# Two-layer network with state-space, attention, MoE, WKV and feed-forward stages

A Trainium2 kernel in Tile, and a series of changes to it. Each change is traced through the code, then its result is given.

The kernel keeps the token array `self.x` in SBUF and runs two layers over it: the state-space, cross-attention and MoE stages, then the WKV, grouped-query and routed feed-forward stages. Each piece of work is a Python generator, and `Plan.play` resumes the generator with the smallest modelled begin time, then rank, then count, so the order in which instructions are written comes from that choice. A generator yields the marks it waits for, the PSUM banks it needs, and hints such as `Plan.ROOM`, which makes its rank 1000 plus its rank modulo 1000. In `layer1` seven PSUM banks are handed out by `take` and `give`, and the pool `work2` holds the tagged SBUF tiles, where `shared`, with its weights from `moe_rest`, and the feed-forward streams have the tags `"hT"`, `"a"` and `"aT"` in common. Inside the emitted program, tracked accesses and slot releases order the engines.

## The inputs

The reference program's inputs, by name, type and shape:

~~~text
x: float32 [64, 64, 256]
ctx_512: float32 [64, 64, 64]
L0_attn_norm_scale: float32 [256]
L0_attn_in_proj_w: float32 [256, 1284]
L0_attn_conv_weight: float32 [4, 512]
L0_attn_conv_bias: float32 [512]
L0_attn_A_log: float32 [4]
L0_attn_dt_bias: float32 [4]
L0_attn_D: float32 [512]
L0_attn_out_proj_w: float32 [512, 256]
L0_xattn_Wq: float32 [2048, 256]
L0_xattn_w_kc_q: float32 [16, 128, 192]
L0_xattn_w_kc_kv: float32 [16, 128, 64]
L0_xattn_W_qr: float32 [16, 192, 64]
L0_xattn_W_kr: float32 [16, 64, 64]
L0_xattn_Wo: float32 [256, 2048]
L0_ffn_Wr: float32 [256, 7]
L0_ffn_br: float32 [7]
L0_ffn_gate_bias: float32 [7]
L0_ffn_Wup: float32 [7, 256, 256]
L0_ffn_bup: float32 [7, 256]
L0_ffn_Wgate: float32 [7, 256, 256]
L0_ffn_bgate: float32 [7, 256]
L0_ffn_Wdown: float32 [7, 256, 256]
L0_ffn_bdown: float32 [7, 256]
L0_ffn_Wsu: float32 [256, 256]
L0_ffn_bsu: float32 [256]
L0_ffn_Wsg: float32 [256, 256]
L0_ffn_bsg: float32 [256]
L0_ffn_Wsd: float32 [256, 256]
L0_ffn_bsd: float32 [256]
L1_attn_time_decay: float32 [256]
L1_attn_time_first: float32 [256]
L1_attn_time_mix_key: float32 [1, 1, 256]
L1_attn_time_mix_value: float32 [1, 1, 256]
L1_attn_time_mix_receptance: float32 [1, 1, 256]
L1_attn_Wk: float32 [256, 256]
L1_attn_Wv: float32 [256, 256]
L1_attn_Wr: float32 [256, 256]
L1_attn_Wo: float32 [256, 256]
L1_ffn_gate_w: float32 [64, 256]
L1_ffn_mask_up_w: float32 [8, 256, 8]
L1_ffn_gate_proj_w: float32 [8, 176, 256]
L1_ffn_up_proj_w: float32 [8, 176, 256]
L1_ffn_down_proj_w: float32 [8, 256, 176]
L1_ffn_inv_map: int32 [8, 8]
~~~

## The kernel

This version passes the check below. Parts that the changes do not touch are left out, as marked.

~~~python
import concourse.bass as bass
import concourse.tile as tile
from concourse import mybir
F32 = mybir.dt.float32
I32 = mybir.dt.int32
AF = mybir.ActivationFunctionType
ALU = mybir.AluOpType
AX = mybir.AxisListType
PSUM = bass.MemoryType.PSUM
P = 128
D = 256
TB = 512
NT = TB // P
S = 64
NB = TB // S
HB = NB // 2
HT = TB // 2
WKV_LEAD = 14
GQA_LEAD = 9
LEAD = 3
NBLK = 8
NH = 2 * NBLK
LN_EPS = 1e-5
RMS_EPS = 1e-6
BIG = 1e30
NEG = -1e38
ET = 256
SLOTS = NBLK * TB
ET_PER_E = NBLK * TB // ET
MAXT = (2 * NBLK * TB + 7 * (ET - 1)) // ET
ROWS = 7 * SLOTS + 8 * ET
HW = 272
PACK = 6 * D + 4
def bc(ap, axis, n):
    ap = ap.unsqueeze(axis)
    shape = list(ap.shape)
    shape[axis] = n
    return ap.to_broadcast(shape)
class Engine:
    def __init__(self, plan, name, engine):
        self.plan, self.name, self.real = plan, name, engine
    def __getattr__(self, op):
        do = getattr(self.real, op)
        if op in ("engine", "value_load"):
            return do
        def issue(*a, **k):
            self.plan.enter(self.name, op, a, k)
            return do(*a, **k)
        return issue
class Plan:
    ROOM, SOON, LAST = "room", "soon", 1000
    COST = dict(vector=(100, 1.17), scalar=(250, 0.75), gpsimd=(300, 1.75), sync=(380, 0))
    AFTER = dict(tensor=250, vector=150, scalar=150, gpsimd=200, sync=100)
    def __init__(self, nc):
        self.real = nc
        for e in ("tensor", "vector", "scalar", "gpsimd", "sync"):
            setattr(self, e, Engine(self, e, getattr(nc, e)))
        self.free = {e: 0.0 for e in ("tensor", "vector", "scalar", "gpsimd", "sync")}
        self.use, self.rings, self.marks = {}, {}, {}
        self.banks, self.bank_of, self.first_at = [], {}, {}
        self.table, self.now, self.end, self.end_dma = None, 0.0, 0.0, 0.0
        self.first, self.moved = None, 0.0
    @staticmethod
    def aps(values):
        for x in values:
            if hasattr(x, "shape") and hasattr(x, "tensor"):
                yield x
    @staticmethod
    def region(ap):
        if not isinstance(ap.offset, int):
            return 0, 1 << 60
        return ap.offset, ap.offset + sum(s * (n - 1) for s, n in list(ap.ap)[1:]) + 1
    @staticmethod
    def columns(ap):
        n = 1
        for k in list(ap.shape)[1:]:
            n *= int(k)
        return n
# ... lines 79 to 92 left out
    def enter(self, engine, op, a, kw):
# ... lines 94 to 99 left out
        for x in ins:
            lo, hi = self.region(x)
            for r in self.use.get(x.name, ()):
                if r[0] < hi and lo < r[1]:
                    start = max(start, r[2] + self.AFTER[engine])
        name = out.name
        if name not in self.use:
            self.use[name] = []
            t = out.tensor
            if getattr(t, "tag_meta", None) is not None:
                ring = self.rings.setdefault(t.tag, [])
                n = t.tag_meta.bufs
                if len(ring) >= n:
                    start = max([start] + [max(r[2], r[3]) + self.AFTER[engine] for r in self.use.get(ring[-n], ())])
                ring.append(name)
        lo, hi = self.region(out)
        for r in self.use[name]:
            if r[0] < hi and lo < r[1]:
                start = max(start, (r[3] if r[4] == engine else max(r[2], r[3])))
        t = self.cost(engine, op, out, ins, a)
        if engine == "scalar" and len(a) > 2 and a[2] in (AF.Exp, AF.Silu):
            if self.table != a[2]:
                start += 1283
                self.table = a[2]
        self.free[engine] = self.issued = start + t
        if self.first is None and engine != "sync":
            self.first = engine
        end = start + t + (170 if engine == "tensor" else 0)
        if "dma" in op:
            n = min(self.columns(x) * int(x.shape[0]) for x in aps)
            self.moved = max(self.moved, end) + 4 * n / 260
            end = self.moved + 2000
        self.use[name] = [r for r in self.use[name] if not (lo <= r[0] and r[1] <= hi)] + [[lo, hi, end, end, engine]]
        for x in ins:
            lo, hi = self.region(x)
            for r in self.use.get(x.name, ()):
                if r[0] < hi and lo < r[1]:
                    r[3] = max(r[3], end)
        if engine == "sync":
            self.end_dma = max(self.end_dma, end)
        else:
            self.end = max(self.end, end)
    def mark(self, *key):
        self.marks[key] = max(self.end, self.end_dma, self.now)
    def take(self):
        return self.banks.pop(0)[1]
    def give(self, *tiles):
        for t in tiles:
            self.banks.append((max(max(u[2], u[3]) for u in self.use[t.name]), self.bank_of.pop(t.name)))
        self.banks.sort()
    def spawn(self, stream, at=0.0, rank=None, n=0):
        self.count += 1
        self.queue.append((at, self.rank if rank is None else rank, self.count, stream, n))
    @staticmethod
    def place(stream):
        while stream.gi_yieldfrom is not None:
            stream = stream.gi_yieldfrom
        return stream.gi_code, stream.gi_frame.f_lineno
    def begin(self, item):
        at, rank, count, stream, n = item
        if n:
            at = max(at, self.banks[n - 1][0])
        return max(at, self.free.get(self.first_at.get(self.place(stream)), 0.0)), rank, count
    def play(self, streams, fillers=()):
        self.queue, self.held, self.count = [], [], 0
        for rank, x in streams:
            self.spawn(x, 0.0, rank)
        waiting = {}
        for x in fillers:
            self.spawn(x, 0.0, self.LAST)
            waiting[id(x)] = x
        while self.held or any(id(x[3]) not in waiting for x in self.queue):
            ready = [x for x in self.queue if x[4] <= len(self.banks)]
            if not ready:
                raise RuntimeError(f"streams wait for {[(h[1], h[4]) for h in self.held][:8]}")
            item = min(ready, key=self.begin)
            self.queue.remove(item)
            at, self.rank, _, stream, n = item
            waiting.pop(id(stream), None)
            place = self.place(stream)
            self.now, self.end, self.end_dma, self.first = at, 0.0, 0.0, None
            for want in stream:
                want = list(want or ())
                n = sum(m for m in want if isinstance(m, int))
                rank = self.rank % self.LAST + (self.LAST if self.ROOM in want else 0)
                done = self.issued if self.SOON in want else self.end or self.end_dma or self.now
                self.held.append((done, [m for m in want if isinstance(m, tuple)], stream, rank, n))
                break
            self.first_at[place] = self.first
            held, self.held = sorted(self.held, key=lambda h: h[0]), []
            for at, want, stream, rank, n in held:
                if all(m in self.marks for m in want):
                    self.spawn(stream, max([at] + [self.marks[m] for m in want]), rank, n)
                else:
                    self.held.append((at, want, stream, rank, n))
        return list(waiting.values())
class Net:
    def __init__(self, tc, io):
        self.tc, self.io = tc, io
        self.nc = self.plan = Plan(tc.nc)
        self.give = self.plan.give
        self.wpools = {}
    def pool(self, name, side, bufs=1):
        return self.tc.alloc_tile_pool(name=name, bufs=bufs, side=side, reuse_waits="tile")
    def load(self, out, in_):
        self.nc.sync.dma_start(out, in_)
    def setup(self):
        nc, io = self.nc, self.io
        self.cp = self.tc.alloc_tile_pool(name="const", bufs=1, side="left")
        self.x = self.cp.tile([P, NBLK * NT, D], F32, name="x_sb")
        xv = io["x"].rearrange("b s d -> (b s) d").rearrange("(n p) d -> p n d", p=P)
        self.load(self.x[:, 0:NT], xv[:, 0:NT])
        self.ident = self.cp.tile([P, P], F32, name="ident")
        self.load(self.ident, io["c_ident"])
        self.mhalf = self.cp.tile([P, NT], F32, name="mhalf")
        nc.gpsimd.memset(self.mhalf, -0.5)
        self.left = self.cp.tile([P, NBLK, 2, NT], I32, name="left")
        self.xv = xv
    def load_rest_of_x(self):
        for b in range(1, NBLK):
            if b > 1:
                yield [("prep", 3)]
            self.load(self.x[:, b * NT:(b + 1) * NT], self.xv[:, b * NT:(b + 1) * NT])
            self.plan.mark("x", b)
            yield
    def mm(self, shape, name):
        i = self.plan.take()
        t = self.pp.tile(shape, F32, tag=f"bank{i}", bufs=1, name=name)
        self.plan.bank_of[t.name] = i
        return t
    def open_psum(self, n):
        self.plan.banks = [(0.0, i) for i in range(n)]
        self.pp = self.tc.alloc_tile_pool(name="psum", bufs=1, space=PSUM, reuse_waits="tile")
    def norm(self, wk, n0, nt, tag, f):
        nc = self.nc
        st = wk.tile([P, nt, 6], F32, tag=tag + "_st", bufs=1, name=tag + "_st")
        mv = f["mv"] = wk.tile([P, nt, 2], F32, tag=tag + "_mv", bufs=2, name=tag + "_mv")
        for t in range(nt):
            nc.vector.bn_stats(st[:, t], self.x[:, n0 + t])
            nc.vector.bn_aggr(mv[:, t], st[:, t])
        rs = f["rs"] = wk.tile([P, nt], F32, tag=tag + "_rs", bufs=2, name=tag + "_rs")
        nc.vector.tensor_scalar(rs, mv[:, :, 1], LN_EPS, None, ALU.add)
        yield
        nc.gpsimd.tensor_tensor(rs, rs, self.mhalf[:, 0:nt], ALU.pow)
        yield
        f["nm"] = self.neg_mean_times(wk, mv, rs, tag + "_nm")
        yield
    def neg_mean_times(self, wk, mv, rs, tag="ln_nm"):
        nm = wk.tile(list(rs.shape), F32, tag=tag, bufs=2, name=tag)
        self.nc.vector.scalar_tensor_tensor(nm, mv[:, :, 0], -1.0, rs, ALU.mult, ALU.mult)
        return nm
    def normed(self, wk, n0, nt, rs, nm, tag):
        h = wk.tile([P, nt, D], F32, tag=tag, bufs=1, name=tag)
        for t in range(nt):
            self.nc.scalar.activation(h[:, t], self.x[:, n0 + t], AF.Identity, bias=nm[:, t:t + 1], scale=rs[:, t:t + 1])
        return h
    def turned(self, h, name):
        ps = self.mm([P, 2, HT], name)
        for c in range(2):
            for t in range(2):
                self.nc.tensor.transpose(ps[:, c, t * P:(t + 1) * P], h[:, t, c * P:(c + 1) * P], self.ident)
        return ps
    def add_to_x(self, n, ps):
        self.nc.vector.tensor_add(self.x[:, n], self.x[:, n], ps)
    def w_ssm(self, side):
# ... lines 265 to 267 left out
        w["in"] = wp.tile([P, 2, 1284], F32, name="w_in")
        self.load(w["in"], io["L0_attn_in_proj_w"].rearrange("(c p) n -> p c n", p=P))
        vec = wp.tile([P, 26], F32, name="ssm_vec")
        self.load(vec, io["ssm_vec"])
        w["ns"], w["cw"], w["cb"], w["D"] = vec[:, 0:2], vec[:, 2:18].rearrange("p (k c) -> p k c", k=4), vec[:, 18:22], vec[:, 22:26]
        w["U"] = wp.tile([P, P], F32, name="ssm_U")
        self.load(w["U"], io["c_U"])
        w["L"] = wp.tile([P, P], F32, name="ssm_L")
        self.load(w["L"], io["c_L"])
        w["dtb"] = wp.tile([P, 4], F32, name="ssm_dtb")
        self.load(w["dtb"], io["L0_attn_dt_bias"].partition_broadcast(P))
        w["A"] = wp.tile([P, 4], F32, name="ssm_A")
        self.load(w["A"], io["L0_attn_A_log"].partition_broadcast(P))
        w["out"] = wp.tile([P, 4, D], F32, name="ssm_out")
# ... lines 282 to 287 left out
    def softplus(self, wk, dt, raw):
        nc = self.nc
        def t(n):
            return wk.tile(list(raw.shape), F32, tag="sp_" + n, bufs=1, name="sp_" + n)
# ... lines 292 to 306 left out
    def ssm_front(self, wk, w, n, f):
# ... lines 308 to 310 left out
        def small(n, s=(P, 2), bufs=2):
            return wk.tile(list(s), F32, tag="sf_" + n, bufs=bufs, name="sf_" + n)
# ... lines 313 to 332 left out
        hT = wk.tile([P, 2, HT], F32, tag="sf_hT", bufs=1, name="sf_hT")
        nc.scalar.copy(hT, ps)
        self.give(ps)
        xs = f["xs"] = wk.tile([P, 4, HT], F32, tag="sf_xs", bufs=2, name="sf_xs")
        sg = f["sg"] = wk.tile([P, 4, HT], F32, tag="sf_sg", bufs=2, name="sf_sg")
        f["g2"] = wk.tile([P, 4, HT], F32, tag="sf_g2", bufs=2, name="sf_g2")
        yield
        def proj(*cols):
            ps = self.mm([P, 2, HT], "proj")
            for i, col in enumerate(cols):
                for c in range(2):
                    te.matmul(ps[:, i], w["in"][:, c, col:col + P], hT[:, c], start=c == 0, stop=c == 1)
            return ps
        def conv(q):
# ... lines 347 to 350 left out
            a = [wk.tile([P, HB, S], F32, tag=f"sf_acc{i}", bufs=2, name=f"sf_acc{i}") for i in range(2)]
# ... lines 352 to 363 left out
        def gate(q):
            yield [1]
            pg = proj(q * P, (q + 1) * P)
            mark("gp", n, q)
            yield
            nc.scalar.activation(sg[:, q:q + 2], pg, AF.Silu)
            self.give(pg)
            yield self.after(("xs", n, q))
            for i in (q, q + 1):
                v.scalar_tensor_tensor(f["g2"][:, i], xs[:, i], w["D"][:, i:i + 1], sg[:, i], ALU.mult, ALU.mult)
            mark("g2", n, q)
# ... lines 375 to 388 left out
        def states():
            yield [1]
            ps = proj(1028, 1156)
            mark("bp", n)
            yield
            bct = f["bc"] = wk.tile([P, 2, HT], F32, tag="sf_bc", bufs=2, name="sf_bc")
            nc.scalar.copy(bct, ps)
            self.give(ps)
            mark("bc", n)
        yield from self.along(decays(), conv(0), conv(2), states(), gate(0), gate(2))
        yield self.after(("xs", n, 0), ("xs", n, 2), ("gp", n, 0), ("gp", n, 2), ("bp", n), ("la", n))
        mark("proj", n)
    def along(self, *streams):
        for x in streams:
            self.plan.spawn(x, self.plan.end)
        yield
    @staticmethod
    def after(*marks):
        return [m for m in marks if isinstance(m, int) or m[1] >= 0]
    def ssm_tile(self, wk, w, n, t, f):
# ... lines 409 to 411 left out
        ul = wk.tile([P, 4, P], F32, tag="ul", bufs=2, name="ul")
# ... lines 413 to 416 left out
        cbm = wk.tile([P, P], F32, tag="cbm", bufs=2, name="cbm")
# ... lines 418 to 423 left out
        m = wk.tile([P, 4, P], F32, tag="m", bufs=2, name="m")
# ... lines 425 to 433 left out
        xdt = wk.tile([P, 4, P], F32, tag="xdt", bufs=2, name="xdt")
# ... lines 435 to 441 left out
        y = wk.tile([P, 4, P], F32, tag="y", bufs=2, name="y")
# ... lines 443 to 454 left out
    def w_xattn(self, side):
# ... lines 456 to 458 left out
        w["q"] = wp.tile([P, 2, 16, S], F32, name="xa_q")
        w["vo"] = wp.tile([P, 8, D], F32, name="xa_vo")
        w["cos"] = wp.tile([P, S], F32, name="xa_cos")
        self.load(w["cos"], self.io["c_cos"])
        w["sin"] = wp.tile([P, S], F32, name="xa_sin")
        self.load(w["sin"], self.io["c_sin"])
        w["kv"] = []
        for i in range(2):
            t = wp.tile([P, HB, P], F32, name=f"xa_kv{i}")
# ... lines 468 to 470 left out
    def prep_xattn(self, wk, w, g):
# ... lines 472 to 474 left out
        def get(tag, n):
            return wk.tile([P, n], F32, tag=tag, bufs=2, name="xp_" + tag)
# ... lines 477 to 521 left out
    def xattn_front(self, wk, w, n, f):
# ... lines 523 to 525 left out
        c2 = wk.tile([P, HB, S], F32, tag="c2", bufs=2, name="c2")
# ... lines 527 to 529 left out
        a = wk.tile([P, HB, S], F32, tag="kva", bufs=1, name="kva")
        b = wk.tile([P, HB, S], F32, tag="kvb", bufs=1, name="kvb")
# ... lines 532 to 546 left out
        kvT = f["kvT"] = wk.tile([P, HB, P], F32, tag="kvT", bufs=2, name="kvT")
# ... lines 548 to 555 left out
        hT = wk.tile([P, 2, HT], F32, tag="xn_hT", bufs=1, name="xn_hT")
# ... lines 557 to 559 left out
        qT = f["qT"] = wk.tile([P, 8, HT], F32, tag="qT", bufs=2, name="qT")
        yield
        def queries(k):
            yield [1]
            ps = self.mm([P, 2, HT], "q_ps")
            for i in range(2):
                hp = 2 * k + i
                for c in range(2):
                    te.matmul(ps[:, i], wq[:, c, hp * P:(hp + 1) * P], hT[:, c], start=c == 0, stop=c == 1)
            yield
            (nc.scalar.copy if k % 2 else v.tensor_copy)(qT[:, 2 * k:2 * k + 2], ps)
            self.give(ps)
            mark("q", n, k)
# ... lines 573 to 575 left out
    def xattn_tile(self, wk, w, n, t, f):
        nc, te, v, gp = self.nc, self.nc.tensor, self.nc.vector, self.nc.gpsimd
        yield self.after(("q", n, 0), ("q", n, 1), ("att", n - 1, t))
        p = wk.tile([P, 16, S], F32, tag="p", bufs=2, name="p")
        mx = wk.tile([P, 16], F32, tag="mx", bufs=2, name="mx")
# ... lines 581 to 595 left out
        sm = wk.tile([P, 16], F32, tag="sm", bufs=2, name="sm")
# ... lines 597 to 601 left out
        pT = wk.tile([P, 8, P], F32, tag="pT", bufs=2, name="pT")
# ... lines 603 to 612 left out
        cT = wk.tile([P, 8, P], F32, tag="ctxT", bufs=2, name="ctxT")
# ... lines 614 to 628 left out
    def w_moe(self, side):
# ... lines 630 to 632 left out
        w["r"] = wp.tile([P, 2, 7], F32, name="moe_r")
        self.load(w["r"], io["L0_ffn_Wr"].rearrange("(c p) e -> p c e", p=P))
        for n, src in (("br", "L0_ffn_br"), ("gb", "L0_ffn_gate_bias"), ("rank", "c_rank"), ("slot", "c_slot")):
            w[n] = wp.tile([P, 7], F32, name="moe_" + n)
            self.load(w[n], io[src].partition_broadcast(P))
        w["before"] = wp.tile([P, P], F32, name="moe_before")
        self.load(w["before"], io["c_before"])
        w["ones"] = wp.tile([P, P], F32, name="moe_ones")
        nc.gpsimd.memset(w["ones"], 1.0)
        w["thr"] = wp.tile([P, ET_PER_E], F32, name="moe_thr")
        self.load(w["thr"], io["c_thr"].partition_broadcast(P))
        w["num"] = wp.tile([1, MAXT], F32, name="moe_num")
        self.load(w["num"], io["c_num"].unsqueeze(0))
        w["h"] = [[wp.tile([P, NT, HW], F32, name=f"moe_h{i}{k}") for k in range(2)] for i in range(2)]
        for t in (t for two in w["h"] for t in two):
            nc.gpsimd.memset(t[:, :, D:], 0.0)
        w["oh"] = wp.tile([P, NBLK, 2, NT, 7], F32, name="moe_oh")
        w["at"] = wp.tile([P, NBLK, 2, NT], F32, name="moe_at")
        w["slots"] = wp.tile([P, NBLK, 2, NT], I32, name="moe_slots")
        w["hs"] = self.tc.dram_tile([ROWS, HW], F32, name="moe_hs")
        w["scatters"] = []
        w["zero"] = wp.tile([P, HW], F32, name="moe_zero")
        w["gap"] = wp.tile([1, 1], F32, name="moe_gap")
        w["run"] = [wp.tile([P, NT + 1, 7], F32, name=f"moe_run{i}") for i in range(2)]
        nc.gpsimd.memset(w["zero"], 0.0)
        w["total"] = w["zero"][:, 0:7]
        b, bs = wp.tile([8, D], F32, name="moe_b"), wp.tile([8, D], F32, name="moe_bs")
# ... lines 660 to 667 left out
    def moe_front(self, wk, w, b):
        nc, te, v, gp = self.nc, self.nc.tensor, self.nc.vector, self.nc.gpsimd
        def t(n, s, bufs=1):
            return wk.tile(s, F32, tag="mr_" + n, bufs=bufs, name="mr_" + n)
# ... lines 672 to 679 left out
        hT = wk.tile([P, 2, TB], F32, tag="mr_hT", bufs=1, name="mr_hT")
# ... lines 681 to 703 left out
        for k in range(2):
            v.tensor_reduce(s1, bg, AX.X, ALU.max)
            v.tensor_tensor(eq, bg, bc(s1, 2, 7), ALU.is_equal)
            v.tensor_mul(eq, eq, bc(w["rank"], 1, NT))
            v.tensor_reduce(s1, eq, AX.X, ALU.max)
            v.tensor_tensor(oh[:, k], eq, bc(s1, 2, 7), ALU.is_equal)
            if k == 0:
# ... lines 711 to 721 left out
        v.tensor_reduce(g2, sel, AX.X, ALU.add)
        v.tensor_tensor(mx, g2[:, 0], g2[:, 1], ALU.max)
        v.tensor_sub(g2, g2, bc(mx, 1, 2))
        yield
# ... lines 726 to 728 left out
        rk = self.mm([P, NT, 7], "rk")
        te.matmul(rk, w["before"], both, start=True, stop=False)
        te.matmul(rk, w["ones"], run[:, 0:NT], start=False, stop=True)
        yield
# ... lines 733 to 735 left out
        v.tensor_mul(sel, oh, bc(slot, 1, 2))
        at = w["at"][:, b]
        v.tensor_reduce(at, sel, AX.X, ALU.add)
        v.tensor_copy(w["slots"][:, b], at)
        v.tensor_add(s2, g2[:, 0], g2[:, 1])
        v.reciprocal(s2, s2)
        for k in range(2):
            v.tensor_mul(ha[k][:, :, D:D + 1].rearrange("p n o -> p (n o)"), g2[:, k], s2)
        yield [("zeros", 0), ("zeros", 1)]
        for k in range(2):
            for i in range(NT):
                yield
                self.moe_row(w, w["slots"][:, b, k, i:i + 1], ha[k][:, i])
        self.plan.mark("route", b)
    def moe_zeros(self, w, i):
        yield [("x", NBLK - 1)]
        for k in range(i * 8 * P, ROWS, 16 * P):
            self.load(w["hs"][k:k + 8 * P].rearrange("(p i) d -> p i d", i=8), bc(w["zero"], 1, 8))
            yield
        self.plan.mark("zeros", i)
    def moe_row(self, w, at, row):
        self.nc.gpsimd.memset(w["gap"], 0.0)
        s = self.nc.gpsimd.indirect_dma_start(w["hs"], bass.IndirectOffsetOnAxis(at, 0), row, None).ins
        self.tc.declare_no_dep(s, group="moe_rows", reason="slots differ")
        self.tc.add_to_no_dep_group("moe_rows", s)
        w["scatters"].append(s)
    def moe_tables(self, wk, w):
        nc, v = self.nc, self.nc.vector
        def t(n, s):
            return wk.tile(s, F32, tag="mt_" + n, bufs=1, name="mt_" + n)
# ... lines 766 to 780 left out
        w["tab"] = wk.tile([1, 2, MAXT], I32, tag="mt_int", bufs=1, name="mt_int")
# ... lines 782 to 786 left out
        v.tensor_reduce(left, of, AX.X, ALU.add)
        v.tensor_add(left, left, w["at"].rearrange("p b k t -> p (b k t)"))
        v.tensor_copy(self.left.rearrange("p b k t -> p (b k t)"), left)
    def moe_mat(self, m, k):
        return m[:, k * 2 * D:(k + 1) * 2 * D].rearrange("p (c n) -> p c n", c=2)
    def moe_tile(self, wk, w, j):
        nc, te, v = self.nc, self.nc.tensor, self.nc.vector
        yield self.after(("tables", 0), ("tile", j - 6))
        e = nc.sync.value_load(w["tab"][0:1, 0, j:j + 1], min_val=0, max_val=7)
        r = nc.sync.value_load(w["tab"][0:1, 1, j:j + 1], min_val=0, max_val=ROWS - ET)
        h = wk.tile([P, 2, HW], F32, tag="ht", bufs=6, name="ht")
        rd = nc.sync.dma_start(h, w["hs"][bass.ds(r, ET)].rearrange("(i p) d -> p i d", p=P)).ins
        for s in w["scatters"]:
            self.tc.add_manual_dep(rd, s.name, mybir.DependencyInfo(mybir.DependencyClass.Sync, mybir.DependencyReason.DATA), reason="rows in their slots")
        w["scatters"] = []
        m = wk.tile([P, PACK], F32, tag="pack", bufs=6, name="pack")
        b = wk.tile([P, D], F32, tag="bias", bufs=6, name="bias")
# ... lines 804 to 810 left out
        yield
        self.plan.mark("begun", j)
        hT = wk.tile([P, 2, ET], F32, tag="htT", bufs=3, name="htT")
        v.tensor_copy(hT, ps)
# ... lines 815 to 817 left out
        y = wk.tile([P, 2, D], F32, tag="y", bufs=3, name="y")
# ... lines 819 to 827 left out
    def expert(self, wk, m, hT, bufs, fills, mats=None, vec=None, uT=None, tag="gT"):
        nc, te = self.nc, self.nc.tensor
        room = [Plan.ROOM, 1] if fills else [1]
        mats = mats or [self.moe_mat(m, k) for k in range(3)]
        vec = m[:, 6 * D:6 * D + 4] if vec is None else vec
        pu = self.mm([P, 2, ET], "u_ps")
        for i in range(2):
# ... lines 835 to 837 left out
        if uT is None:
            uT = wk.tile([P, 2, ET], F32, tag="uT", bufs=bufs, name="uT")
# ... lines 840 to 848 left out
        gT = wk.tile([P, 2, ET], F32, tag=tag, bufs=bufs, name="gT")
# ... lines 850 to 856 left out
        for i in range(2):
            for c in range(2):
                te.matmul(ps[:, i], gT[:, c, i * P:(i + 1) * P], mats[2][:, c], start=c == 0, stop=c == 1)
        yield
        return ps
    def shared(self, wk, n, m, mats=None, vec=None):
        yield [Plan.ROOM]
        if m is not None and ("begun", 0) in self.plan.marks:
            return
        self.shared_left.remove(n)
        yield self.after(("rows", n // 2), ("shared", n - 2))
        b = wk.tile([P, 2, 2, HT], F32, tag="hT", bufs=2, name="sh_hT")
        hT, uT = b[:, 0], b[:, 1]
        self.load(hT, self.hTd[n // 2][:, :, (n % 2) * HT:(n % 2 + 1) * HT])
        yield [Plan.ROOM, 1]
        ps = yield from self.expert(wk, m, hT, 3, True, mats, vec, uT, "aT")
        self.nc.vector.tensor_add(self.x[:, 2 * n:2 * n + 2], self.x[:, 2 * n:2 * n + 2], ps)
        self.give(ps)
        self.plan.mark("shared", n)
    def moe_phase(self, wk, w):
        self.ys = self.tc.dram_tile([MAXT * ET, D], F32, name="moe_ys")
        pack = wk.tile([P, PACK], F32, tag="shared", bufs=1, name="moe_shared")
        self.load(pack, self.io["moe_pack"][7])
        def tables():
            yield self.after(("route", NBLK - 1), 1)
            self.moe_tables(wk, w)
            self.plan.mark("tables", 0)
        self.shared_left = list(range(NH))
        with self.tc.manual_schedule():
            self.plan.play([(0, self.moe_front(wk, w, NBLK - 1)), (0, tables())] + [(0, self.moe_tile(wk, w, j)) for j in range(MAXT)],
                           [self.shared(wk, n, pack) for n in range(8)])
    def moe_rest(self, wk):
        ug = wk.tile([P, 4 * D], F32, tag="a", bufs=2, name="sh_ug")
        self.load(ug, self.io["moe_pack"][7][:, 0:4 * D])
        dn = wk.tile([P, 2 * D + 4], F32, tag="a", bufs=2, name="sh_d")
        self.load(dn, self.io["moe_pack"][7][:, 4 * D:])
        mats = [m.rearrange("p (c n) -> p c n", c=2) for m in (ug[:, 0:2 * D], ug[:, 2 * D:4 * D], dn[:, 0:2 * D])]
        return [self.shared(wk, n, None, mats, dn[:, 2 * D:]) for n in self.shared_left]
    def moe_collect(self, b, k, i):
        self.nc.gpsimd.indirect_dma_start(self.x[:, b * NT + i], None, self.ys, bass.IndirectOffsetOnAxis(self.left[:, b, k, i:i + 1], 0),
                                          compute_op=ALU.add)
    def w_wkv(self, side):
# ... lines 899 to 901 left out
        for n in "kvro":
            w[n] = wp.tile([P, 2, D], F32, name="wkv_" + n)
            self.load(w[n], io["L1_attn_W" + n].rearrange("(c p) n -> p c n", p=P))
        vec = wp.tile([P, 10], F32, name="wkv_vec")
# ... lines 906 to 909 left out
        w["tdp"] = wp.tile([P, 2, HB, S + 1], F32, name="wkv_tdp")
# ... lines 911 to 915 left out
    def wkv_padded(self, wk, n, fill, bufs=1):
        t = wk.tile([P, 2 * HB, S + 1], F32, tag="wk_" + n, bufs=bufs, name="wk_" + n)
        self.nc.gpsimd.memset(t[:, :, 0:1], fill)
        return t
    def wkv_plain(self, wk, n, bufs=1):
        t = wk.tile([P, 2, HB * S], F32, tag="wk_" + n, bufs=bufs, name="wk_" + n)
        return t, t.rearrange("p c (b s) -> p (c b) s", s=S)
# ... lines 923 to 941 left out
        def mixed(j):
            t, tv = self.wkv_plain(wk, "mix", 2)
            for c in range(2):
                q = slice(c * HB, (c + 1) * HB)
                v.scalar_tensor_tensor(tv[:, q], d[:, q], w["m"][:, j, c:c + 1], prv[:, q], ALU.mult, ALU.add)
            return t
        def proj(n, t):
            ps = self.mm([P, 2, HB * S], "p" + n)
            for m in range(2):
                for c in range(2):
                    te.matmul(ps[:, m], w[n][:, c, m * P:(m + 1) * P], t[:, c], start=c == 0, stop=c == 1)
            return ps
        def seq(ps):
            return ps.rearrange("p c (b s) -> p (c b) s", s=S)
# ... lines 956 to 976 left out
    def wkv_scan(self, wk, w, n, f):
# ... lines 978 to 980 left out
        NQ = 2 * HB
        kp, vs, er = f["kp"], f["vs"], f["er"]
        k = kp[:, :, 1:]
        def flat(t):
            return t.rearrange("p q s -> p (q s)")
        mx = wk.tile([P, NQ, S + 1], F32, tag="wk_mx", bufs=1, name="wk_mx")
# ... lines 987 to 1012 left out
        den = wk.tile([P, NQ, S + 1], F32, tag="wk_den", bufs=1, name="wk_den")
# ... lines 1014 to 1021 left out
        num = wk.tile([P, NQ, S + 1], F32, tag="wk_num", bufs=1, name="wk_num")
# ... lines 1023 to 1040 left out
    def w_gqa(self, side):
# ... lines 1042 to 1044 left out
        w["mask"] = wp.tile([P, 2], F32, name="gqa_mask")
        self.load(w["mask"], io["c_kvmask"])
        w["c"] = wp.tile([P, NT, 4, 32], F32, name="gqa_c")
# ... lines 1048 to 1050 left out
        for i in range(3):
            t = wp.tile([P, 4, 4, 32], F32, name=f"gqa_q{i}")
            nc.gpsimd.memset(t, 0.0)
            w["q"].append(t)
        t = w["v"] = wp.tile([P, NB, 4, 2, 16], F32, name="gqa_v")
# ... lines 1056 to 1059 left out
    def gqa_front(self, wk, w, blk, f):
# ... lines 1061 to 1077 left out
        kb = f["kb"] = wk.tile([P, NB, 2, S], F32, tag="kb", bufs=1, name="kb")
# ... lines 1079 to 1082 left out
    def gqa_turned(self, wk, qa, tag):
        yield [1]
        pq = self.mm([P, 4, P], "pq")
        for g in range(4):
            self.nc.tensor.transpose(pq[:, g], qa[:, g].rearrange("p k c -> p (k c)"), self.ident)
        yield
        qT = wk.tile([P, 4, P], F32, tag=tag, bufs=2, name=tag)
        self.nc.scalar.copy(qT, pq)
        self.give(pq)
        yield [4]
        return qT
    def gqa_tile(self, wk, w, n, f):
# ... lines 1095 to 1122 left out
        pT = wk.tile([P, 4, 2, 4 * S], F32, tag="pT", bufs=2, name="pT")
# ... lines 1124 to 1133 left out
        oT = wk.tile([P, 4, P], F32, tag="oT", bufs=2, name="oT")
# ... lines 1135 to 1141 left out
        rc = wk.tile([P, 4, 8], F32, tag="rc", bufs=2, name="rc")
        v.reciprocal(rc, po[:, :, :, 8])
        at = wk.tile([P, D], F32, tag="at", bufs=2, name="at")
# ... lines 1145 to 1149 left out
    def w_ffn(self, side):
# ... lines 1151 to 1153 left out
        w["r"] = wp.tile([P, 2, S], F32, name="ffn_r")
        w["gu"] = wp.tile([P, 8, 2, 352], F32, name="ffn_gu")
        w["d"] = wp.tile([P, 11, D], F32, name="ffn_d")
        w["mgu"] = wp.tile([P, 2, 352], F32, name="ffn_mgu")
        w["soft"] = wp.tile([P, NT, 4, 32], F32, name="ffn_soft")
        nc.gpsimd.memset(w["soft"], 0.0)
        idx = wp.tile([S, 4, 2, 8], I32, name="ffn_idx")
        for q in range(2):
            self.load(idx[:, :, q], io["L1_ffn_inv_map"][4 * q:4 * q + 4].partition_broadcast(S))
        w["at"] = wp.tile([S, S], F32, name="ffn_at")
        neg = wp.tile([S, S], F32, name="ffn_neg")
        row = wp.tile([S, 1], F32, name="ffn_row")
        self.load(row, io["c_row"])
        v = nc.vector
        v.tensor_copy(w["at"], idx.rearrange("p i q s -> p (i q s)"))
        v.tensor_scalar(neg, w["at"], 0.0, float(S), ALU.is_lt, ALU.mult)
        v.tensor_add(w["at"], w["at"], neg)
        v.tensor_scalar(w["at"], w["at"], 0.0, S - 1.0, ALU.max, ALU.min)
        v.tensor_scalar(w["at"], w["at"], row, None, ALU.is_equal)
        return w
    def load_ffn(self, w):
        io = self.io
        self.load(w["r"], io["ffn_rT"].rearrange("(c p) e -> p c e", p=P))
        yield
        for g in range(8):
            self.load(w["gu"][:, g], io["ffn_guT"][g].rearrange("(c p) n -> p c n", p=P))
            yield
        self.load(w["d"], io["ffn_dT"].rearrange("(c p) n -> p c n", p=P))
        self.plan.mark("loads", 0)
    def prep_ffn(self, wk, w):
        yield [("loads", 0)]
        for q in range(2):
            mu = wk.tile([P, 4, 2, P], F32, tag="fr_h", bufs=1, name="ffn_mu")
            self.load(mu, self.io["ffn_mu"].rearrange("g (c p) n -> p g c n", p=P)[:, 4 * q:4 * q + 4])
            for i in range(4):
                yield [Plan.ROOM, 1] if i == 0 else [Plan.ROOM]
                if i == 0:
                    ps = self.mm([P, 352], "mgu_ps")
                for c in range(2):
                    self.nc.tensor.matmul(ps, mu[:, i, c], w["gu"][:, 4 * q + i, c], start=i + c == 0, stop=i + c == 4)
            yield
            self.nc.vector.tensor_copy(w["mgu"][:, q], ps)
            self.give(ps)
        self.plan.mark("masks", 0)
    def ffn_front(self, wk, w, i, n0, nt, f):
        nc, te, v, gp = self.nc, self.nc.tensor, self.nc.vector, self.nc.gpsimd
        def t(n, s, bufs=1, tag=None):
            return wk.tile(s, F32, tag="fr_" + (tag or n), bufs=bufs, name="fr_" + n)
        group, f["n0"] = i, n0
        yield self.after(("gqa", n0 + nt - 1), ("gqa", n0 + nt - 2), ("routed", i - 1), ("ffn", self.before(i)), ("masks", 0))
        yield from self.norm(wk, n0, nt, "fn", f)
        rs, nm = f["rs"], f["nm"]
        h = wk.tile([P, nt, D], F32, tag="fr_h", bufs=1, name="fr_h")
        for i in range(nt):
            gp.tensor_scalar(h[:, i], self.x[:, n0 + i], rs[:, i:i + 1], nm[:, i:i + 1], ALU.mult, ALU.add)
        yield
        hT = f["hT"] = wk.tile([P, 2, nt * P], F32, tag="hT", bufs=2, name="hT")
        for c in range(2):
# ... lines 1212 to 1215 left out
            yield
            (v.tensor_copy if c else nc.scalar.copy)(hT[:, c], ps)
            self.give(ps)
        yield [1]
# ... lines 1220 to 1224 left out
        s1, sc = t("s1", [P, nt]), t("sc", [P, nt, S], tag="A")
        v.tensor_reduce(s1, pl, AX.X, ALU.max)
        v.tensor_sub(sc, pl, bc(s1, 2, S))
        self.give(pl)
# ... lines 1229 to 1236 left out
        for i in range(nt):
            v.max(m8[:, i], sc[:, i])
            v.match_replace(rest[:, i], m8[:, i], sc[:, i], 0.0)
        v.tensor_sub(sc, sc, rest)
# ... lines 1241 to 1250 left out
        for i in range(nt):
            te.matmul(pf[:, i], weT[:, i * P:(i + 1) * P], w["at"], start=True, stop=True)
        yield
        fl, z = t("fl", [P, nt * 8, 8], tag="A"), t("z", [P, nt * 8, 8], tag="B")
# ... lines 1255 to 1260 left out
        v.tensor_add(fl, fl, z)
        v.tensor_reduce(mx, fl, AX.X, ALU.max)
        v.tensor_sub(fl, fl, bc(mx, 2, 8))
        yield
# ... lines 1265 to 1277 left out
        smT = f["smT"] = t("smT", [P, nt * P], 2)
        nc.scalar.copy(smT, pm)
        self.give(pm)
        self.plan.mark("routed", group)
    def ffn_tile(self, wk, w, group, n, f):
        nc, te, v = self.nc, self.nc.tensor, self.nc.vector
        yield self.after(("routed", group), ("ffn", n - 2)) + [("shared", n) for n in self.shared_left]
        t = n - f["n0"]
        tok = slice(t * P, (t + 1) * P)
        room = [Plan.ROOM]
        a = wk.tile([P, 8, 176], F32, tag="a", bufs=2, name="a")
        al = a.rearrange("p g n -> p (g n)")
        for q in range(2):
            pg = []
            for j in range(4):
                yield [Plan.ROOM, 1] + self.after(("held", n - 1))
                ps = self.mm([P, 352], "gu_ps")
                pg.append(ps)
                if 4 * q + j == 7:
                    self.plan.mark("held", n)
                for c in range(2):
                    te.matmul(ps, f["hT"][:, c, tok], w["gu"][:, 4 * q + j, c], start=c == 0, stop=False)
            for j in range(4):
                r = slice(32 * j, 32 * j + 32)
                te.matmul(pg[j], f["smT"][r, tok], w["mgu"][r, q], start=False, stop=True)
            yield
            for j in range(4):
                nc.scalar.activation(a[:, 4 * q + j], pg[j][:, 0:176], AF.Silu)
            yield
            for j in range(4):
                e, k = 4 * q + j, t * 8 + 2 * j + q
                v.scalar_tensor_tensor(a[:, e], a[:, e], f["sca"][:, k:k + 1], pg[j][:, 176:352], ALU.mult, ALU.mult)
            self.give(*pg)
        aT = []
        yield self.after(("summed", n - 1))
        for k0, k1 in ((0, 4), (4, 8), (8, 11)):
            yield [Plan.ROOM, Plan.SOON, 1]
            pa = self.mm([P, 4, P], "aT_ps")
            for k in range(k0, k1):
                te.transpose(pa[:, k - k0], al[:, k * P:(k + 1) * P], self.ident)
            b = wk.tile([P, 4, P], F32, tag="aT", bufs=3, name="aT")
            aT.append((k0, k1, pa, b))
        yield
        for k0, k1, pa, b in aT:
            (v.tensor_copy if k0 == 4 else nc.scalar.copy)(b[:, 0:k1 - k0], pa[:, 0:k1 - k0])
            self.give(pa)
        yield [Plan.ROOM]
        acc = self.pp.tile([P, D], F32, tag="acc", bufs=1, name="acc")
        for k0, k1, _, b in aT:
            for k in range(k0, k1):
                te.matmul(acc, b[:, k - k0], w["d"][:, k], start=k == 0, stop=k == 10)
        yield
        self.add_to_x(n, acc)
        self.plan.mark("summed", n)
        yield
        self.plan.mark("ffn", n)
        self.load(self.ov[:, n], self.x[:, n])
    def collect(self, n):
        yield self.after(("wkv", n - 4), ("collect", n - 1), ("shared", n))
        for k in range(2):
            for i in range(2):
                self.moe_collect(n // 2, k, 2 * (n % 2) + i)
                yield [Plan.SOON]
        self.plan.mark("collect", n)
    GROUPS = [(0, 2), (2, 2)] + [(n, NT) for n in range(NT, NBLK * NT, NT)]
    def before(self, i):
        return sum(self.GROUPS[i - 2]) - 1 if i > 1 else -1
    def layer1(self, wk, w_wkv, w_gqa, w_ffn):
        streams = [(0, x) for x in self.moe_rest(wk) + [self.load_ffn(w_ffn), self.prep_ffn(wk, w_ffn)]]
        fs = [{} for _ in range(NH + NBLK)]
        streams += [(n, self.collect(n)) for n in range(NH)]
        for n in range(NH):
            streams += [(n, self.wkv_front(wk, w_wkv, n, fs[n])), (n, self.wkv_scan(wk, w_wkv, n, fs[n]))]
        for b in range(NBLK):
            g = fs[NH + b]
            streams.append((2 * b, self.gqa_front(wk, w_gqa, b, g)))
            streams += [(2 * b + t // 2, self.gqa_tile(wk, w_gqa, NT * b + t, g)) for t in range(NT)]
        for i, (n0, nt) in enumerate(self.GROUPS):
            f = {}
            streams.append((n0 // 2, self.ffn_front(wk, w_ffn, i, n0, nt, f)))
            streams += [(n // 2, self.ffn_tile(wk, w_ffn, i, n, f)) for n in range(n0, n0 + nt)]
        with self.tc.manual_schedule():
            self.plan.play(streams)
    def layer0(self, wk, w_ssm, w_xattn, w_moe):
        streams = [(0, self.load_rest_of_x())] + [(0, self.prep_xattn(wk, w_xattn, g)) for g in range(4)]
        for n in range(NH):
            f, g = {}, {}
            streams.append((0, self.ssm_front(wk, w_ssm, n, f)))
            streams += [(0, self.ssm_tile(wk, w_ssm, n, t, f)) for t in range(2)]
            streams.append((0, self.xattn_front(wk, w_xattn, n, g)))
            streams += [(0, self.xattn_tile(wk, w_xattn, n, t, g)) for t in range(2)]
        streams += [(0, self.moe_front(wk, w_moe, b)) for b in range(NBLK - 1)] + [(0, self.moe_zeros(w_moe, i)) for i in range(2)]
        with self.tc.manual_schedule():
            self.plan.play(streams)
    def run(self):
        self.setup()
# ... lines 1374 to 1387 left out
        for p in (wk, w_moe["pool"], self.pp):
            p.release()
        w_ffn = self.w_ffn("left")
        self.open_psum(7)
        wk = self.pool("work2", "left")
        self.layer1(wk, w_wkv, w_gqa, w_ffn)
        for p in (wk, w_ffn["pool"], w_gqa["pool"], w_wkv["pool"], self.pp):
            p.release()
        self.cp.release()
def host_layout(inputs):
# ... lines 1398 to 1404 left out
    def cols(*vs):
        return np.ascontiguousarray(np.concatenate([v.reshape(-1, P) for v in vs]).T)
# ... lines 1407 to 1435 left out
    g["c_cos"], g["c_sin"] = np.tile(cos, (2, 1)), np.tile(sin, (2, 1))
# ... lines 1437 to 1445 left out
def kernel(**inputs):
# ... lines 1447 to 1450 left out
    for name, a in host_layout(inputs).items():
        arrays[f"in_{name}_dram"] = a
        io[name] = nc.dram_tensor(f"in_{name}_dram", a.shape, mybir.dt.from_np(a.dtype), kind="ExternalInput").ap()
    io["out"] = nc.dram_tensor("out_0_dram", (64, S, D), F32, kind="ExternalOutput").ap()
# ... lines 1455 to 1459 left out
~~~

## The check

Each version is built for the chip and then run in the instruction-level simulator with its race detector on. The run must end, and the outputs must be finite and agree with the reference within bounds. A version can fail by a data race (a PSUM bank conflict among them), a semaphore race, a deadlock, NaN or inf, wrong values, a read of memory that it has not written, or a refusal by the build. The simulator fills memory that was never written with NaN and refuses most reads of bytes that still belong to an earlier tile. Tile gives a tile its slot at its first write; tiles of one tag take their slots in the order in which the code first writes them, while other ready work may be reordered; a deadlock over slots is found when the kernel is built.

## Change 1, to the kernel above

~~~diff
--- before.py
+++ after.py
@@ -161,7 +161,7 @@
             at = max(at, self.banks[n - 1][0])
         return max(at, self.free.get(self.first_at.get(self.place(stream)), 0.0)), rank, count
     def play(self, streams, fillers=()):
-        self.queue, self.held, self.count = [], [], 0
+        self.queue, self.held, self.count, self.start = [], [], 0, min(self.free.values())
         for rank, x in streams:
             self.spawn(x, 0.0, rank)
         waiting = {}
@@ -1200,7 +1200,7 @@
         def t(n, s, bufs=1, tag=None):
             return wk.tile(s, F32, tag="fr_" + (tag or n), bufs=bufs, name="fr_" + n)
         group, f["n0"] = i, n0
-        yield self.after(("gqa", n0 + nt - 1), ("gqa", n0 + nt - 2), ("routed", i - 1), ("ffn", self.before(i)), ("masks", 0))
+        yield self.after(("gqa", n0 + nt - 1), ("gqa", n0 + nt - 2), ("routed", i - 1), ("ffn", self.before(i)), ("masks", 0)) + [("shared", n) for n in self.shared_left]
         yield from self.norm(wk, n0, nt, "fn", f)
         rs, nm = f["rs"], f["nm"]
         h = wk.tile([P, nt, D], F32, tag="fr_h", bufs=1, name="fr_h")
~~~

`play` now records `self.start`, which nothing else here reads, and `ffn_front` also waits for the mark `("shared", n)` of every n in `shared_left`. Two things are to be checked: whether `shared_left` still names all unfinished `shared` streams when each `ffn_front` first runs, and whether no `shared` stream waits, through marks, PSUM banks or slots of `"hT"`, on work behind an `ffn_front`.

`spawn` is not altered, so every stream that `layer1` hands to `play` starts through `self.spawn(x, 0.0, rank)` at time 0.0. `first_at` has no engine for the start of `ffn_front`, so `begin` yields 0.0 with rank `n0 // 2`, from 0 to 14. That first step issues nothing; it builds the list and yields. A `shared` stream's first step yields `[Plan.ROOM]`, which makes its rank 0 % 1000 + 1000 = 1000, and `self.shared_left.remove(n)` stands behind that yield. All nine `ffn_front` streams read the list before the first removal. `self.start` is stored and enters no comparison.

`shared` waits for `("rows", n // 2)`, `("shared", n - 2)` and banks one at a time through `[Plan.ROOM, 1]`. The marks printed in the ffn streams are "routed", "held", "summed" and "ffn", and `shared` asks for none of them. `ffn_front` takes banks and writes `"hT"` only after its wait, and `ffn_tile` takes banks and writes `"aT"` only after "routed". Until then at most one even and one odd `shared` stream are under way, two tiles for `bufs=2`. No `shared` stream waits on work behind an `ffn_front`, so no circle closes.

Verdict: it passes the check.

Result: the version passed the check.

## Change 2, to the kernel above

This one passes the check and is taken as given; a later change starts from it.

~~~diff
--- before.py
+++ after.py
@@ -149,7 +149,7 @@
         self.banks.sort()
     def spawn(self, stream, at=0.0, rank=None, n=0):
         self.count += 1
-        self.queue.append((at, self.rank if rank is None else rank, self.count, stream, n))
+        self.queue.append((max(at, self.start), self.rank if rank is None else rank, self.count, stream, n))
     @staticmethod
     def place(stream):
         while stream.gi_yieldfrom is not None:
@@ -161,7 +161,7 @@
             at = max(at, self.banks[n - 1][0])
         return max(at, self.free.get(self.first_at.get(self.place(stream)), 0.0)), rank, count
     def play(self, streams, fillers=()):
-        self.queue, self.held, self.count = [], [], 0
+        self.queue, self.held, self.count, self.start = [], [], 0, min(self.free.values())
         for rank, x in streams:
             self.spawn(x, 0.0, rank)
         waiting = {}
~~~

## Change 3, on top of change 2

~~~diff
--- before.py
+++ after.py
@@ -1200,7 +1200,7 @@
         def t(n, s, bufs=1, tag=None):
             return wk.tile(s, F32, tag="fr_" + (tag or n), bufs=bufs, name="fr_" + n)
         group, f["n0"] = i, n0
-        yield self.after(("gqa", n0 + nt - 1), ("gqa", n0 + nt - 2), ("routed", i - 1), ("ffn", self.before(i)), ("masks", 0))
+        yield self.after(("gqa", n0 + nt - 1), ("gqa", n0 + nt - 2), ("routed", i - 1), ("ffn", self.before(i)), ("masks", 0)) + [("shared", n) for n in self.shared_left]
         yield from self.norm(wk, n0, nt, "fn", f)
         rs, nm = f["rs"], f["nm"]
         h = wk.tile([P, nt, D], F32, tag="fr_h", bufs=1, name="fr_h")
@@ -1281,7 +1281,7 @@
         self.plan.mark("routed", group)
     def ffn_tile(self, wk, w, group, n, f):
         nc, te, v = self.nc, self.nc.tensor, self.nc.vector
-        yield self.after(("routed", group), ("ffn", n - 2)) + [("shared", n) for n in self.shared_left]
+        yield self.after(("routed", group), ("ffn", n - 2))
         t = n - f["n0"]
         tok = slice(t * P, (t + 1) * P)
         room = [Plan.ROOM]
@@ -1343,7 +1343,7 @@
     def before(self, i):
         return sum(self.GROUPS[i - 2]) - 1 if i > 1 else -1
     def layer1(self, wk, w_wkv, w_gqa, w_ffn):
-        streams = [(0, x) for x in self.moe_rest(wk) + [self.load_ffn(w_ffn), self.prep_ffn(wk, w_ffn)]]
+        streams = [(0, x) for x in self.moe_rest(wk)] + [(1, x) for x in [self.load_ffn(w_ffn), self.prep_ffn(wk, w_ffn)]]
         fs = [{} for _ in range(NH + NBLK)]
         streams += [(n, self.collect(n)) for n in range(NH)]
         for n in range(NH):
~~~

The wait for the `("shared", n)` marks moves from `ffn_tile` to `ffn_front`, and `load_ffn` and `prep_ffn` take rank 1. Two things are to be checked: whether each `ffn_front` reads `shared_left` before any `shared` stream removes its entry, and whether `("routed", group)` alone keeps every first write of `ffn_tile`'s `"a"` behind the last reads of `sh_ug` and `sh_d`.

`play` sets `self.start` before its first `spawn`, so every stream that `layer1` hands to it is queued at exactly that time. The start of `ffn_front` has no engine in `first_at`, so `begin` gives `self.start` with rank `n0 // 2`, at most 14. A `shared` stream's first step issues nothing and yields `[Plan.ROOM]`; it returns at the same time with rank 1000, and only then reaches `self.shared_left.remove(n)`. The nine `ffn_front` streams have all built their lists by then, so each list names every stream that `moe_rest` made.

`("routed", group)` is marked on the last line of `ffn_front`, behind the wait for all those marks. Each `("shared", n)` is marked after that stream's `expert` has returned, and only these streams receive `sh_ug` and `sh_d`, as `mats` and `vec`. When an `ffn_tile` passes "routed", every read of the two tiles has been written earlier in the code. Its `a` then takes one of the two `"a"` slots, and the release it waits for depends on earlier instructions alone. The `"hT"` tiles of `ffn_front` and the `"aT"` tiles of `ffn_tile` also follow all of `shared`, so none of the three tags can close a circle. Rank 1 changes neither what `load_ffn` and `prep_ffn` wait for nor the one bank that `prep_ffn` holds over yields that ask for none.

Verdict: it passes the check.

Result: the version passed the check.

## Change 4, to the kernel above

~~~diff
--- before.py
+++ after.py
@@ -1200,7 +1200,7 @@
         def t(n, s, bufs=1, tag=None):
             return wk.tile(s, F32, tag="fr_" + (tag or n), bufs=bufs, name="fr_" + n)
         group, f["n0"] = i, n0
-        yield self.after(("gqa", n0 + nt - 1), ("gqa", n0 + nt - 2), ("routed", i - 1), ("ffn", self.before(i)), ("masks", 0))
+        yield self.after(("gqa", n0 + nt - 1), ("gqa", n0 + nt - 2), ("routed", i - 1), ("ffn", self.before(i)), ("masks", 0)) + [("shared", n) for n in self.shared_left]
         yield from self.norm(wk, n0, nt, "fn", f)
         rs, nm = f["rs"], f["nm"]
         h = wk.tile([P, nt, D], F32, tag="fr_h", bufs=1, name="fr_h")
~~~

`ffn_front` now waits for the `("shared", n)` mark of every entry in `shared_left`, as `ffn_tile` already does. Two things are to be checked: whether `shared_left` is still complete when each `ffn_front` first runs, and whether every `shared` stream can reach its mark without a PSUM bank, a mark or an `"hT"` slot that depends on an `ffn_front`.

The first step of `ffn_front` runs from its `def` to the changed `yield` without issuing an instruction. It is spawned at 0.0 with rank `n0 // 2`, between 0 and 14, and no engine is recorded for its start. `shared` reaches `self.shared_left.remove(n)` only after `yield [Plan.ROOM]`, which puts it back at time 0.0 with rank 1000. `play` takes the smaller rank at equal time, so all nine lists are built while `shared_left` is whole.

A `shared` stream needs `("rows", n // 2)`, `("shared", n - 2)`, banks asked for as `[Plan.ROOM, 1]`, one `"hT"` slot and one `"aT"` slot. It names no mark of the ffn streams. Those streams hold no bank and no such slot yet: `ffn_front` asks after its wait, and `ffn_tile` waits for "routed" as well as for the `shared` marks. The wait on `n - 2` leaves at most two `shared` streams under way, one per slot of `bufs=2` for `"hT"` and within the three slots of `"aT"`.

Every `"hT"` tile of `ffn_front` thus follows the last read of every `sh_hT`. Later groups wait for `("ffn", self.before(i))`, the last tile of group i - 2, so two groups share the two slots and each slot wait points at earlier instructions.

Verdict: it passes the check.

Result: the version passed the check.
